# A change to a kernel

A Trainium2 kernel in raw Bass. Each change is traced through the code before it is run; then its result is given, and at the end why.

## The inputs

From the reference program:

~~~python
kernel_name = 'mk_perceiver_d1_seqx_r8_3adc09'
~~~

The reference program's inputs, by name, type and shape:

~~~text
x: float32 [128, 32, 128]
ctx_1024: float32 [128, 257, 128]
mask_Bx1xSxS2_bf0: bool [128, 1, 32, 257]
L0_xattn_wq_w: float32 [128, 128]
L0_xattn_wq_b: float32 [128]
L0_xattn_wk_w: float32 [128, 128]
L0_xattn_wk_b: float32 [128]
L0_xattn_wv_w: float32 [128, 128]
L0_xattn_wv_b: float32 [128]
L0_xattn_wo_w: float32 [128, 128]
L0_xattn_wo_b: float32 [128]
L0_xattn_ln_g: float32 [128]
L0_xattn_ln_b: float32 [128]
L0_attn_Wq: float32 [128, 128]
L0_attn_bq: float32 [128]
L0_attn_Wk: float32 [128, 128]
L0_attn_bk: float32 [128]
L0_attn_Wv: float32 [128, 128]
L0_attn_bv: float32 [128]
L0_attn_Wpos: float32 [128, 128]
L0_attn_Wout: float32 [128, 128]
L0_attn_bout: float32 [128]
L0_attn_u_bias: float32 [16, 8]
L0_attn_v_bias: float32 [16, 8]
L0_attn_ln_gamma: float32 [128]
L0_attn_ln_beta: float32 [128]
L0_ffn_router_w: float32 [128, 8]
L0_ffn_router_b: float32 [8]
L0_ffn_routed_w1: float32 [8, 128, 64]
L0_ffn_routed_w3: float32 [8, 128, 64]
L0_ffn_routed_w2: float32 [8, 64, 128]
L0_ffn_shared_w1: float32 [2, 128, 64]
L0_ffn_shared_w3: float32 [2, 128, 64]
L0_ffn_shared_w2: float32 [2, 64, 128]
~~~

## The kernel

This version passes the check below. Parts that the changes do not touch are left out, as marked.

~~~python
import math
import numpy as np
import concourse.bass as bass
from concourse import mybir
NB, S, D = 128, 32, 128
S2 = 257
ARENA = 13900
HEADS, HD = 16, 8
P = 128
BT = P // S
TILES = NB // BT
GT = 4
PR = 4
HG = P // S
POS = 2 * S - 1
EXPERTS, HID, SHARED = 8, 64, 2
FR, FS = EXPERTS * HID, SHARED * HID
FF = FR + FS
CHUNKS = FF // P
EPS = 1e-5
DK = float(np.float32(np.sqrt(np.float16(HD))) + np.float32(1e-8))
GW = D + 1
OW = 36
WEIGHT_BLOCKS = [
# ... lines 25 to 31 left out
ROW_BLOCKS = [("xbv", D), ("xbo", D), ("ln_g", D), ("ln_b", D), ("abv", D), ("abo", D), ("rb", EXPERTS)]
def offsets(blocks):
    at, out = 0, {}
    for name, n in blocks:
        out[name] = (at, n)
        at += n
    return out, at
WEIGHT_AT, WEIGHT_COLS = offsets(WEIGHT_BLOCKS)
ROW_AT, ROW_COLS = offsets(ROW_BLOCKS)
def perceiver_kernel(nc, x, ctx_main, ctx_last, mask, weights, rows, out, pos_scratch, v_scratch):
    f32 = mybir.dt.float32
    ALU = mybir.AluOpType
    ACT = mybir.ActivationFunctionType
    AX = mybir.AxisListType.X
    from contextlib import ExitStack
    ctx = ExitStack()
    with ctx:
        def sb(name, shape, dt=f32):
            return ctx.enter_context(nc.sbuf_tensor(name, shape, dt))
        def sem(name):
            return ctx.enter_context(nc.semaphore(name))
        w_sb = sb("w_sb", [P, WEIGHT_COLS])
        row_sb = sb("row_sb", [P, ROW_COLS])
        def W(name):
            at, n = WEIGHT_AT[name]
            return w_sb[:, at:at + n]
        def ROW(name):
            at, n = ROW_AT[name]
            return row_sb[:, at:at + n]
        x_all = sb("x_all", [P, TILES, D])
        q_all = sb("q_all", [P, NB, S])
        k_all = sb("k_all", [P, NB * S])
# ... lines 64 to 66 left out
        xbq_s, xbv_n, qu_b, qv_b = (cols[:, n:n + 1] for n in range(4))
        bk_heads = sb("bk_heads", [P, P])
        pos_blk = sb("pos_blk", [P, HEADS, POS])
        mask_sb = sb("mask_sb", [P, S * S2 // 4])
        pos_st = mask_sb[:, 0:PR * HEADS * S].rearrange("p (r n) -> p r n", r=PR)
        flag = sb("flag", [P, 2])
        flag_tile = sb("flag_tile", [P, TILES])
        k_blk = sb("k_blk", [P, 2, HEADS, GT * P])
        v_blk = sb("v_blk", [P, 2, BT, HG, OW])
        arena = sb("arena", [P, ARENA])
        def phase():
            at = [0]
            def part(name, shape):
                n = int(np.prod(shape[1:]))
                assert at[0] + n <= ARENA, name
                flat = arena[0:shape[0], at[0]:at[0] + n]
                at[0] += n
                names = [f"d{k}" for k in range(len(shape) - 1)]
                if len(names) == 1:
                    return flat
                return flat.rearrange(f"p ({' '.join(names)}) -> p {' '.join(names)}", **dict(zip(names[1:], shape[2:])))
            return part
# ... lines 89 to 117 left out
        xn = cross_part("xn", [P, 2, D])
        xnt = cross_part("xnt", [P, 2, P])
        v_st = cross_part("v_st", [P, 2, D])
        qv = sb("qv", [P, 2, NB])
        pos_sb = attend_part("pos_sb", [P, 2, GT, HEADS * S])
        v_rep = attend_part("v_rep", [P, 2, GT * BT, D])
        qu = attend_part("qu", [P, 2, P])
        sc = attend_part("sc", [P, 2, HEADS * S])
        mx = attend_part("mx", [P, 2, HEADS])
        z_sb = attend_part("z_sb", [P, 2, HEADS * S])
        e_sb = attend_part("e_sb", [P, 2, HEADS * S])
        et = attend_part("et", [P, 2, HG, P])
        rden = attend_part("rden", [P, 2, HG, HG])
        cn = attend_part("cn", [P, 2, D])
        cnt = attend_part("cnt", [P, 2, P])
# ... lines 133 to 152 left out
        bank = [ctx.enter_context(nc.psum_tensor(f"bank{n}", [P, 512], f32)) for n in range(8)]
# ... lines 154 to 171 left out
        v_stored = [sem("v_stored0"), sem("v_stored1")]
        qv_done, p_ps, p_done = sem("qv_done"), sem("p_ps"), sem("p_done")
        pos_stored = [sem(f"pos_stored{r}") for r in range(PR)]
        pos_in = [sem("pos_in0"), sem("pos_in1")]
        vrep_in = [sem("vrep_in0"), sem("vrep_in1")]
        kblk_in = [sem("kblk_in0"), sem("kblk_in1")]
        vblk_done, xb_done, qu_done, s_ps, sc_done, mx_done, z_done, e_done = (
            sem(n) for n in ("vblk_done", "xb_done", "qu_done", "s_ps", "sc_done", "mx_done", "z_done", "e_done"))
        et_ps, et_done, o_ps, rden_done, cn_done, cnt_ps, cnt_done, a_ps, x_att = (
            sem(n) for n in ("et_ps", "et_done", "o_ps", "rden_done", "cn_done", "cnt_ps", "cnt_done", "a_ps", "x_att"))
# ... lines 182 to 190 left out
        out_tok = out.rearrange("(t b) s d -> t (b s) d", b=BT)
        def at(buf, t):
            return buf[:, bass.ds(t, 1), :].rearrange("p o n -> p (o n)")
        def dram_at(ap, t):
            return ap[bass.ds(t, 1)].rearrange("o p n -> (o p) n")
        def pipeline(eng, step, depth, unroll=2):
            peel = -(-depth // unroll) * unroll
            for i in range(peel):
                step(i, i % unroll, lambda k, i=i: i >= k)
            with eng.Fori(0, (TILES - peel) // unroll) as turn:
                for n in range(unroll):
                    step(unroll * turn + (peel + n), n, lambda k: True)
            for i in range(TILES, TILES + depth):
                step(i, i % unroll, lambda k, i=i: i - k < TILES)
        def rounds(eng, body, total, ring=2):
            for slot in range(ring):
                body(slot, slot, True)
            with eng.Fori(0, total // ring - 1) as turn:
                for slot in range(ring):
                    body(ring * turn + (ring + slot), slot, False)
        def loads_in(t, slot, n, ring=2):
            return t * (16 // ring * n) + (16 * n - 16 // ring * n * slot)
        def group_in(t, m, n):
            return (t - m) * (2 * n) + 16 * n
        def cap(count):
            return min(count, TILES) if isinstance(count, int) else count
        def is_step(i, n):
            return isinstance(i, int) and i == n
        block = ctx.enter_context(nc.Block())
        @block.sync
        def _(sp):
            sp.dma_start(x_all[:], x_tok).then_inc(x_in, 16)
            sp.dma_start(w_sb[:], weights).then_inc(weights_in, 16)
            sp.dma_start(row_sb[:], rows.partition_broadcast(P)).then_inc(weights_in, 16)
            def load_context(i, slot, on):
                if on(0):
                    if on(2):
                        sp.wait_ge(g_ps, 2 * i - 2)
                    sp.dma_start(c_sb[:, slot, :, :, 0:D], ctx_main[bass.ds(i, 1)].rearrange("o p b c d -> (o p) b c d")).then_inc(ctx_in[slot], 16)
                    sp.dma_start(cl_sb[:, slot, :, 0:D], ctx_last[bass.ds(i, 1)]).then_inc(ctx_in[slot], 16)
                if is_step(i, 1):
                    sp.dma_start(mask_sb[:].bitcast(mybir.dt.uint8), mask).then_inc(mask_in, 16)
                if on(8):
                    sp.wait_ge(v_done, i - 7)
                    sp.dma_start(dram_at(v_scratch, i - 8), v_st[:, slot, :]).then_inc(v_stored[slot], 16)
            sp.wait_ge(ones_set, 1)
            sp.wait_ge(last_ones_set, 1)
            pipeline(sp, load_context, 8)
            pos_tok = pos_scratch.rearrange("(t b) i n -> t (b i) n", b=BT)
            v_tok = v_scratch.rearrange("t (b j) d -> j (t b) d", b=BT)
            def store_position(i, slot):
                sp.wait_ge(p_done, i + 3)
                sp.dma_start(pos_scratch[:, bass.ds(i, 1), :].rearrange("b o n -> b (o n)"), pos_st[:, slot, :]).then_inc(pos_stored[slot], 16)
            def load_keys(g, slot, h):
                sp.dma_start(k_blk[HD * h:HD * h + HD, slot, h, :],
                             k_all[HD * h:HD * h + HD, bass.ds(g * (GT * P), GT * P)]).then_inc(kblk_in[slot], 16)
            def load_values(g, slot):
                for h in range(HG):
                    sp.dma_start(v_rep[S * h:S * h + S, slot, :, :], v_tok[:, bass.ds(g * (GT * BT), GT * BT), :]).then_inc(vrep_in[slot], 16)
            with sp.Fori(0, S // 2 // PR) as turn:
                for slot in range(PR):
                    store_position(PR * turn + slot, slot)
            sp.wait_ge(k_done, TILES)
            sp.wait_ge(zeros_set, 1)
            for i in range(S // 2, S):
                store_position(i, i % PR)
                load_keys(0, 0, i - S // 2)
            for s in range(2):
                sp.wait_ge(v_stored[s], 16 * TILES // 2)
            load_values(0, 0)
            for s in range(PR):
                sp.wait_ge(pos_stored[s], 16 * S // PR)
            sp.wait_ge(zeros_set, 2)
            def load_group(g, slot, first):
                if not first:
                    sp.wait_ge(sc_done, GT * g - GT)
                sp.dma_start(pos_sb[:, slot, :, :], pos_tok[bass.ds(g * GT, GT)].rearrange("t p n -> p t n")).then_inc(pos_in[slot], 16)
                if is_step(g, 0):
                    return
                if not first:
                    sp.wait_ge(s_ps, GT * g - GT)
                for h in range(HEADS):
                    load_keys(g, slot, h)
                if not first:
                    sp.wait_ge(vblk_done, GT * g - GT)
                load_values(g, slot)
            rounds(sp, load_group, TILES // GT)
            with sp.Fori(0, TILES // 2) as pair:
                for slot in range(2):
                    t = 2 * pair + slot
                    sp.wait_ge(x_out, t + 1)
                    sp.dma_start(dram_at(out_tok, t), at(x_all, t)).then_inc(out_stored[slot], 16)
            for s in range(2):
                sp.wait_ge(out_stored[s], 16 * TILES // 2)
        @block.gpsimd
        def _(pool):
# ... lines 287 to 292 left out
            def cross(i, slot, on):
# ... lines 294 to 297 left out
                if on(1):
                    pool.wait_ge(x1_done, i)
                    pool.tensor_tensor(at(x1b, i - 1), x1[:, other, :], ROW("xbo"), ALU.add).then_inc(x1b_done, 1)
                if on(4):
                    pool.wait_ge(ven_done, i - 3)
# ... lines 303 to 306 left out
                if on(5):
                    pool.wait_ge(yn_done, i - 4)
                    pool.tensor_tensor(fin[:, other, :], yn[:, other, :], ROW("ln_g"), ALU.mult).then_inc(fin_mul, 1)
                    pool.wait_ge(fin_mul, i - 4)
                    pool.tensor_tensor(fin2[:, other, :], fin[:, other, :], ROW("ln_b"), ALU.add).then_inc(fin_add, 1)
                    pool.wait_ge(fin_add, i - 4)
                    pool.tensor_tensor(at(x_all, i - 5), at(x_all, i - 5), fin2[:, other, :], ALU.add).then_inc(x_new, 1)
            pipeline(pool, cross, 6)
            for s in range(2):
                pool.memset(k_blk[:, s], 0.0).then_inc(zeros_set, 1)
            pool.wait_ge(ct_done, TILES)
            for s in range(2):
                pool.tensor_copy(v_blk[:, s, :, :, 32:OW].rearrange("p b g o -> p (b g) o"),
                                 W("ones4").unsqueeze(1).broadcast_to([P, BT * HG, 4])).then_inc(zeros_set, 1)
            pool.wait_ge(x_new, TILES)
            pool.wait_ge(xn_done, TILES)
            def spread(t, n, on):
                slot, group, r = n % 2, n // GT, n % GT
                if r == 0:
                    pool.wait_ge(vrep_in[group], group_in(t, n, HG))
                if on(2):
                    pool.wait_ge(o_ps, t - 1)
                pool.tensor_tensor(v_blk[:, slot, :, :, 0:32], v_rep[:, group, BT * r:BT * r + BT, :].rearrange("p b (g n) -> p b g n", g=HG),
                                   W("vmask").unsqueeze(1).unsqueeze(1).broadcast_to([P, BT, HG, 32]), ALU.mult).then_inc(vblk_done, 1)
                pool.tensor_tensor(at(x_all, t), at(x_all, t), ROW("abo"), ALU.add).then_inc(xb_done, 1)
            for t in range(2 * GT):
                spread(t, t, lambda k, t=t: t >= k)
            with pool.Fori(0, TILES // (2 * GT) - 1) as turn:
                for n in range(2 * GT):
                    spread(2 * GT * turn + (2 * GT + n), n, lambda k: True)
            def gate(i, slot, on):
                if on(0):
                    pool.wait_ge(ve3_done, i + 1)
                    pool.tensor_tensor(rs3[:, slot:slot + 1], ve3[:, slot:slot + 1], half[:], ALU.pow).then_inc(rs3_done, 1)
                if on(2):
                    pool.wait_ge(sg_done, i - 1)
                    pool.wait_ge(gates_done, i - 1)
                    pool.tensor_tensor(sgg[:, slot, :].rearrange("p (e n) -> p e n", e=EXPERTS), sg[:, slot, 0:FR].rearrange("p (e n) -> p e n", e=EXPERTS),
                                       gates[:, slot, :].unsqueeze(2).broadcast_to([P, EXPERTS, HID]), ALU.mult).then_inc(sgg_done, 1)
            pipeline(pool, gate, 2)
        @block.scalar
        def _(act):
            act.wait_ge(weights_in, 32)
            act.wait_ge(cols_set, 4)
            def cross(i, slot, on):
                if on(0):
                    act.wait_ge(xt_ps, i + 1)
                    act.activation(x1t[:, slot, :], bank[0][:, 0:P], ACT.Copy).then_inc(xt_done, 1)
                    if on(2):
                        act.wait_ge(vs_ps, i - 1)
                    act.wait_ge(g_ps, 2 * i + 1)
                    act.activation(g_sb[:, slot, 0:2, :], bank[2][:, 0:2 * GW].rearrange("p (b n) -> p b n", b=2), ACT.Copy).then_inc(g_done, 1)
                    if on(2):
                        act.wait_ge(c_ps, i - 1)
                    act.wait_ge(qt_ps, i + 1)
                    act.activation(qt[:, slot, :], bank[0][:, P:2 * P], ACT.Identity, bias=xbq_s, scale=1.0 / DK).then_inc(qt_done, 1)
                if on(5):
                    s = (slot + 1) % 2
# ... lines 365 to 367 left out
                    act.wait_ge(xnt_ps, i - 4)
                    act.activation(xnt[:, s, :], bank[7][:, 0:P], ACT.Identity, bias=W("beta"), scale=W("gamma")).then_inc(xnt_done, 1)
                if on(0):
                    act.wait_ge(g_ps, 2 * i + 2)
                    act.activation(g_sb[:, slot, 2:4, :], bank[3][:, 0:2 * GW].rearrange("p (b n) -> p b n", b=2), ACT.Copy).then_inc(g_done, 1)
                if on(5):
                    act.wait_ge(qk_ps, i - 4)
                    act.activation(q_all[:, bass.ds((i - 5) * BT, BT), :].rearrange("p b s -> p (b s)"), bank[7][:, P:2 * P], ACT.Copy).then_inc(q_done, 1)
                    act.activation(k_all[:, bass.ds((i - 5) * P, P)], bank[7][:, 2 * P:3 * P], ACT.Identity, bias=W("abk")).then_inc(k_done, 1)
            pipeline(act, cross, 7)
            act.wait_ge(q_done, TILES)
            with act.Fori(0, S // 2) as pair:
                for slot in range(2):
                    i = 2 * pair + slot
                    act.wait_ge(p_ps, i + 1)
                    act.activation(qv[:, slot, :], q_all[:, :, bass.ds(i, 1)].rearrange("p b o -> p (b o)"), ACT.Identity, bias=qv_b).then_inc(qv_done, 1)
            def attend(i, n, on):
                slot = n % 2
                if on(0):
                    if on(2):
                        act.wait_ge(s_ps, i - 1)
                    act.activation(qu[:, slot, :], q_all[:, bass.ds(i * BT, BT), :].rearrange("p b s -> p (b s)"), ACT.Identity, bias=qu_b).then_inc(qu_done, 1)
                if on(2):
                    act.wait_ge(z_done, i - 1)
                    if on(4):
                        act.wait_ge(et_ps, i - 3)
                    act.activation(e_sb[:, slot, :], z_sb[:, slot, :], ACT.Exp, scale=1.0 / math.sqrt(HD)).then_inc(e_done, 1)
                    act.wait_ge(et_ps, i - 1)
                    if on(4):
                        act.wait_ge(o_ps, i - 3)
                    act.activation(et[:, slot, :, :].rearrange("p g n -> p (g n)"), bank[2 + slot][:, :], ACT.Copy).then_inc(et_done, 1)
                if on(3):
                    s = (slot + 1) % 2
                    act.wait_ge(cnt_ps, i - 2)
                    if on(5):
                        act.wait_ge(a_ps, i - 4)
                    act.activation(cnt[:, s, :], bank[5][:, 0:P], ACT.Copy).then_inc(cnt_done, 1)
            pipeline(act, attend, 5)
            def feed(i, slot, on):
                if on(0):
                    act.wait_ge(x3t_ps, i + 1)
                    if on(2):
                        act.wait_ge(ffb_ps, i - 1)
                    act.activation(x3t[:, slot, :], bank[6][:, 0:P], ACT.Copy).then_inc(x3t_done, 1)
                if on(2):
                    act.wait_ge(ht_ps, i - 1)
                    if on(4):
                        act.wait_ge(f_ps, i - 3)
                    act.activation(ht[:, slot, 512:FF], bank[2 + 2 * slot][:, 2 * FS:3 * FS], ACT.Copy)
                    act.activation(ht[:, slot, 0:512], bank[3][:, :], ACT.Copy).then_inc(ht_done, 1)
                if on(0):
                    act.wait_ge(dz_done, i + 1)
                    act.activation(th[:, slot:slot + 1], dz[:, slot:slot + 1], ACT.Tanh, scale=0.5).then_inc(th_done, 1)
                    if on(2):
                        act.wait_ge(h_done, i - 1)
                        act.wait_ge(sgg_done, i - 1)
                    act.wait_ge(ab_ps, i + 1)
                    act.activation(sg[:, slot, 0:FR], bank[0][:, :], ACT.Silu)
                    act.wait_ge(ffb_ps, i + 1)
                    act.activation(sg[:, slot, FR:FF], bank[2 + 2 * slot][:, 0:FS], ACT.Silu).then_inc(sg_done, 1)
            pipeline(act, feed, 4)
        @block.vector
        def _(dve):
# ... lines 431 to 441 left out
            def moments(slot, src, stat, mv, ve, st_sem, mv_sem, ve_sem, count, scale, eps):
                dve.bn_stats(stat[:, slot, :], src).then_inc(st_sem, 1)
                dve.wait_ge(st_sem, count)
                dve.nop(nofuse=True)
                dve.bn_aggr(mv[:, slot, :], stat[:, slot, :]).then_inc(mv_sem, 1)
                dve.wait_ge(mv_sem, count)
                dve.tensor_scalar(ve[:, slot:slot + 1], mv[:, slot, 1:2], scale, eps, ALU.mult, ALU.add).then_inc(ve_sem, 1)
            def mask_flags():
                dve.wait_ge(mask_in, 16)
                dve.tensor_reduce(flag[:, 0:1], mask_sb[:].bitcast(mybir.dt.int32), AX, ALU.max).then_inc(flag_set, 1)
                dve.wait_ge(flag_set, 1)
                dve.tensor_scalar(flag[:, 1:2], flag[:, 0:1], 0.0, None, ALU.is_gt).then_inc(flag_set, 1)
                dve.wait_ge(flag_set, 2)
                dve.tensor_scalar(flag_tile[:], W("batch_tile"), flag[:, 1:2], None, ALU.mult).then_inc(ftile_set, 1)
            def mask_poison():
                dve.wait_ge(poison_sum, 1)
                dve.tensor_scalar(poison[:], bank[6][:, 0:TILES], -3.0e38, 3.0e38, ALU.mult, ALU.mult).then_inc(poison_set, 1)
                dve.wait_ge(poison_set, 1)
            def cross(i, slot, on):
# ... lines 461 to 490 left out
                if on(7):
                    dve.wait_ge(v_ps, i - 6)
                    if on(9):
                        dve.wait_ge(v_stored[other], loads_in(i - 9, other, 1))
                    dve.tensor_tensor(v_st[:, other, :], bank[6][:, P:2 * P], ROW("abv"), ALU.add).then_inc(v_done, 1)
                if on(2):
                    dve.wait_ge(t_ps, i - 1)
                    for b in range(BT):
                        dve.scalar_tensor_tensor(t_sb[:, slot, b, :], ROW("xbv"), g_sb[:, slot, b, D:GW],
                                                 bank[4][:, b * D:(b + 1) * D], ALU.mult, ALU.add).then_inc(t_done, 1)
                if on(3):
                    dve.wait_ge(c_ps, i - 2)
                    dve.wait_ge(rv_done, i - 2)
                    dve.tensor_tensor(ct_sb[:, other, :], bank[5][:, P:2 * P], rv_sb[:, other, :], ALU.add).then_inc(ct_done, 1)
                if on(2):
                    dve.wait_ge(vs_ps, i - 1)
                    dve.tensor_scalar(vs_sb[:, slot, :], bank[1][:, P:P + BT], xbv_n, None, ALU.add).then_inc(vs_done, 1)
                if on(4):
                    if on(6):
                        dve.wait_ge(fin_mul, i - 5)
                    dve.wait_ge(rsn_done, i - 3)
                    dve.tensor_scalar(yn[:, slot, :], y_sb[:, slot, :], mvn[:, slot, 0:1], rsn[:, slot:slot + 1], ALU.subtract, ALU.mult).then_inc(yn_done, 1)
                if on(2):
                    dve.wait_ge(vs_done, i - 1)
                    dve.wait_ge(r_ps, i - 1)
                    dve.tensor_tensor(rv_sb[:, slot, :].rearrange("p (b s) -> p b s", b=BT), bank[1][:, 0:P].rearrange("p (b s) -> p b s", b=BT),
                                      vs_sb[:, slot, :].unsqueeze(2).broadcast_to([P, BT, S]), ALU.mult).then_inc(rv_done, 1)
                if is_step(i, 2):
                    mask_flags()
            pipeline(dve, cross, 9)
            dve.sem_inc(p_done, 2)
            def keep_positions(i, slot, first):
                dve.wait_ge(p_ps, i + 3)
                if not first:
                    dve.wait_ge(pos_stored[slot], loads_in(i - PR, slot, 1, PR))
                dve.tensor_copy(pos_st[:, slot, :], bank[slot % 2][:, :]).then_inc(p_done, 1)
            rounds(dve, keep_positions, S, PR)
            def heads(ap):
                return ap.rearrange("p (h j) -> p h j", h=HEADS)
            def attend(i, n, on):
                slot, other = n % 2, (n + 1) % 2
                if on(0):
                    dve.wait_ge(s_ps, i + 1)
                    if n % GT == 0:
                        dve.wait_ge(pos_in[n // GT], group_in(i, n, 1))
                    dve.tensor_tensor(sc[:, slot, :], bank[slot][:, :], pos_sb[:, n // GT, n % GT, :], ALU.add).then_inc(sc_done, 1)
                if on(2):
                    dve.wait_ge(o_ps, i - 1)
                    dve.reciprocal(rden[:, slot, :, :], bank[4][:, 0:HG * OW].rearrange("p (g n) -> p g n", g=HG)[:, :, 32:OW]).then_inc(rden_done, 1)
                if on(0):
                    dve.wait_ge(sc_done, i + 1)
                    dve.tensor_reduce(mx[:, slot, :], heads(sc[:, slot, :]), AX, ALU.max).then_inc(mx_done, 1)
                if on(2):
                    dve.wait_ge(rden_done, i - 1)
                    if on(4):
                        dve.wait_ge(cnt_ps, i - 3)
                    dve.tensor_tensor(cn[:, slot, :].rearrange("p (g h n) -> p g h n", g=HG, h=HG),
                                      bank[4][:, 0:HG * OW].rearrange("p (g n) -> p g n", g=HG)[:, :, 0:32].rearrange("p g (h n) -> p g h n", h=HG),
                                      rden[:, slot, :, :].unsqueeze(3).broadcast_to([P, HG, HG, HD]), ALU.mult).then_inc(cn_done, 1)
                if on(0):
                    dve.wait_ge(mx_done, i + 1)
                    if on(2):
                        dve.wait_ge(e_done, i - 1)
                    dve.tensor_tensor(heads(z_sb[:, slot, :]), heads(sc[:, slot, :]),
                                      mx[:, slot, :].unsqueeze(2).broadcast_to([P, HEADS, S]), ALU.subtract).then_inc(z_done, 1)
                if on(3):
                    dve.wait_ge(a_ps, i - 2)
                    dve.wait_ge(xb_done, i - 2)
                    dve.tensor_tensor(at(x_all, i - 3), bank[6][:, 0:D], at(x_all, i - 3), ALU.add).then_inc(x_att, 1)
            pipeline(dve, attend, 4, 2 * GT)
            def feed(i, slot, on):
                other = (slot + 1) % 2
                L = lg[:, slot, :]
                mine = L.unsqueeze(2).broadcast_to([P, EXPERTS, EXPERTS])
                theirs = L.unsqueeze(1).broadcast_to([P, EXPERTS, EXPERTS])
                if on(5):
                    dve.wait_ge(f_ps, i - 4)
                    dve.tensor_tensor(at(x_all, i - 5), bank[5][:, 0:D], at(x_all, i - 5), ALU.add).then_inc(x_out, 1)
                if on(1):
                    if on(3):
                        dve.wait_ge(x3t_ps, i - 2)
                    dve.wait_ge(rs3_done, i)
                    dve.tensor_scalar(x3[:, other, :], at(x_all, i - 1), mv3[:, other, 0:1], rs3[:, other:other + 1], ALU.subtract, ALU.mult).then_inc(x3_done, 1)
                if on(2):
                    dve.wait_ge(lg_ps, i - 1)
                    dve.tensor_tensor(L, bank[6][:, P:P + EXPERTS], ROW("rb"), ALU.add).then_inc(lg_done, 1)
                if on(3):
                    if on(5):
# ... lines 579 to 581 left out
                if on(2):
                    dve.wait_ge(lg_done, i - 1)
                    dve.nop(nofuse=True)
                    dve.max(m8[:, slot, :], L).then_inc(m8_done, 1)
                    dve.tensor_tensor(cmp_eq[:, slot], theirs, mine, ALU.is_equal).then_inc(eq_done, 1)
                    dve.wait_ge(m8_done, i - 1)
# ... lines 588 to 627 left out
        def _(pe):
# ... lines 629 to 634 left out
            def cross(j, slot, on):
                other = (slot + 1) % 2
                def gram(half):
                    g = bank[2 + half]
                    for n in range(2):
                        b = 2 * half + n
                        o = g[:, n * GW:(n + 1) * GW]
                        mm(o, c_sb[:, slot, b, 0, 0:D], c_sb[:, slot, b, 0, :], start=True, stop=False)
                        mm(o, c_sb[:, slot, b, 1, 0:D], c_sb[:, slot, b, 1, :], start=False, stop=False)
                        last = mm(o, cl_sb[:, slot, b, 0:D], cl_sb[:, slot, b, :], start=False, stop=True)
                    last.then_inc(g_ps, 1)
# ... lines 646 to 674 left out
                if on(5):
# ... lines 676 to 679 left out
                    if on(6):
                        pe.wait_ge(v_done, j - 5)
                    mm(bank[6][:, P:2 * P], xnt[:, other, :], W("awv"), start=True, stop=True).then_inc(v_ps, 1)
                if on(1):
                    if on(2):
# ... lines 685 to 690 left out
                if on(0):
# ... lines 692 to 695 left out
                    last.then_inc(t_ps, 1)
                    mm(bank[1][:, P:P + BT], W("xwv"), g_sb[:, slot, :, D], start=True, stop=True).then_inc(vs_ps, 1)
                if on(1):
                    pe.wait_ge(m_done, j)
# ... lines 700 to 703 left out
                            last = mm(bank[5][r, P + S * b:P + S * b + S], m_sb[r, other, b, :], qt[r, other, S * b:S * b + S], start=True, stop=True)
                    last.then_inc(c_ps, 1)
            pipeline(pe, cross, 5)
            pe.sem_inc(p_ps, 2)
            pe.wait_ge(ct_done, TILES)
            with pe.Fori(0, S // 2) as pair:
                for slot in range(2):
                    i = 2 * pair + slot
                    pe.wait_ge(qv_done, i + 1)
                    pe.wait_ge(p_done, i + 1)
                    pe.nop(nofuse=True)
                    mm(bank[slot][:, :].rearrange("p (h j) -> p h j", h=HEADS), qv[:, slot, :], pos_blk[:, :, bass.ds((S - 1 - slot) - 2 * pair, S)],
                       start=True, stop=True).then_inc(p_ps, 1)
            pe.wait_ge(p_done, S + 2)
            pe.wait_ge(v_done, TILES)
            def attend(j, n, on):
                slot, other = n % 2, (n + 1) % 2
                if on(0):
                    pe.wait_ge(qu_done, j + 1)
                    if n % GT == 0:
                        pe.wait_ge(kblk_in[n // GT], group_in(j, n, HEADS))
                    if on(2):
                        pe.wait_ge(sc_done, j - 1)
                    for b in range(BT):
                        last = mm(bank[slot][S * b:S * b + S, :].rearrange("p (h j) -> p h j", h=HEADS), qu[:, slot, S * b:S * b + S],
                                  k_blk[:, n // GT, :, P * (n % GT) + S * b:P * (n % GT) + S * b + S], start=True, stop=True)
                    last.then_inc(s_ps, 1)
                if on(2):
                    pe.wait_ge(et_done, j - 1)
                    pe.wait_ge(vblk_done, j - 1)
                    if on(3):
                        pe.wait_ge(cn_done, j - 2)
                    for g in range(HG):
                        for b in range(BT):
                            last = mm(bank[4][S * b:S * b + S, g * OW:(g + 1) * OW], et[:, slot, g, S * b:S * b + S],
                                      v_blk[:, slot, b, g, :], start=True, stop=True)
                    last.then_inc(o_ps, 1)
                if on(1):
                    pe.wait_ge(e_done, j)
                    if on(3):
                        pe.wait_ge(et_done, j - 2)
                    for g in range(HG):
                        last = nc.tensor.transpose(bank[2 + other][:, g * P:(g + 1) * P], e_sb[:, other, g * P:(g + 1) * P], ident)
                    last.then_inc(et_ps, 1)
                if on(2):
                    pe.wait_ge(cn_done, j - 1)
                    if on(3):
                        pe.wait_ge(cnt_done, j - 2)
                    nc.tensor.transpose(bank[5][:, 0:P], cn[:, slot, :], ident).then_inc(cnt_ps, 1)
                if on(3):
                    pe.wait_ge(cnt_done, j - 2)
                    if on(4):
                        pe.wait_ge(x_att, j - 3)
                    mm(bank[6][:, 0:D], cnt[:, other, :], W("awo"), start=True, stop=True).then_inc(a_ps, 1)
            pipeline(pe, attend, 3, 2 * GT)
            pe.wait_ge(x_att, TILES)
            def feed(j, slot, on):
                if on(0):
                    pe.wait_ge(x3_done, j + 1)
                    if on(1):
                        pe.wait_ge(lg_done, j)
                    nc.tensor.transpose(bank[6][:, 0:P], x3[:, slot, :], ident).then_inc(x3t_ps, 1)
                if on(2):
                    pe.wait_ge(h_done, j - 1)
                    if on(3):
                        pe.wait_ge(ht_done, j - 2)
                    for c in range(CHUNKS):
                        o = bank[3][:, c * P:(c + 1) * P] if c < 4 else bank[2 + 2 * slot][:, 2 * FS:3 * FS]
                        last = nc.tensor.transpose(o, hh[:, slot, c * P:(c + 1) * P], ident)
                    last.then_inc(ht_ps, 1)
                if on(0):
                    pe.wait_ge(x3t_done, j + 1)
                    mm(bank[6][:, P:P + EXPERTS], x3t[:, slot, :], W("router"), start=True, stop=True).then_inc(lg_ps, 1)
                    if on(1):
                        pe.wait_ge(sg_done, j)
                    mm(bank[0][:, :], x3t[:, slot, :], W("w1")[:, 0:FR], start=True, stop=True).then_inc(ab_ps, 1)
                    mm(bank[1 + 6 * slot][:, :], x3t[:, slot, :], W("w3")[:, 0:FR], start=True, stop=True)
                    if on(2):
                        pe.wait_ge(ht_done, j - 1)
                    mm(bank[2 + 2 * slot][:, 0:FS], x3t[:, slot, :], W("w1")[:, FR:FF], start=True, stop=True)
                    mm(bank[2 + 2 * slot][:, FS:2 * FS], x3t[:, slot, :], W("w3")[:, FR:FF], start=True, stop=True).then_inc(ffb_ps, 1)
                if on(2):
                    pe.wait_ge(ht_done, j - 1)
                    if on(3):
                        pe.wait_ge(x_out, j - 2)
                    for c in range(CHUNKS):
                        last = mm(bank[5][:, 0:D], ht[:, slot, c * P:(c + 1) * P], W("w2")[:, c * D:(c + 1) * D],
                                  start=(c == 0), stop=(c == CHUNKS - 1))
                    last.then_inc(f_ps, 1)
            pipeline(pe, feed, 2)
def position_table():
    pos = np.arange(S, dtype=np.float32)[:, None]
    div = np.exp(np.arange(0, D, 2, dtype=np.float32) * np.float32(-math.log(10000.0) / D)).astype(np.float32)
    ang = pos * div
    plus = np.stack([np.sin(ang), np.cos(ang)], axis=-1).reshape(S, D)
    minus = np.stack([np.sin(-ang), np.cos(-ang)], axis=-1).reshape(S, D)
    return np.concatenate([plus[::-1], minus[1:]], axis=0).astype(np.float32)
# ... lines 801 to 816 left out
def kernel(**inputs):
# ... lines 818 to 820 left out
    X, A, F = "L0_xattn_", "L0_attn_", "L0_ffn_"
    def experts(name):
        return np.concatenate([a[F + "routed_" + name].transpose(1, 0, 2).reshape(D, FR),
                               a[F + "shared_" + name].transpose(1, 0, 2).reshape(D, FS)], axis=1)
# ... lines 825 to 847 left out
    args = [nc.dram_tensor(n, v.shape, mybir.dt.from_np(v.dtype), kind="ExternalInput").ap() for n, v in arrays.items()]
    out = nc.dram_tensor("out_x", (NB, S, D), f32, kind="ExternalOutput").ap()
    pos_scratch = nc.dram_tensor("pos_scratch", (NB, S, HEADS * S), f32, kind="Internal").ap()
    v_scratch = nc.dram_tensor("v_scratch", (TILES, P, D), f32, kind="Internal").ap()
    perceiver_kernel(nc, *args, out, pos_scratch, v_scratch)
    r = run_bass_kernel_spmd(nc, [arrays], core_ids=[0])
    return r.results[0]["out_x"]
~~~

## The check

Each version is built for the chip and then run in the instruction-level simulator with its race detector on. The run must end, and the outputs must be finite and agree with the reference within bounds. A version can fail by a data race, a semaphore race, a deadlock, NaN or inf, wrong values, a read of memory that it has not written, or a refusal by the build. The simulator fills memory that was never written with NaN and refuses most reads of bytes that still belong to an earlier tile.

## Change 1, to the kernel above

~~~diff
--- before.py
+++ after.py
@@ -118,7 +118,7 @@
         xn = cross_part("xn", [P, 2, D])
         xnt = cross_part("xnt", [P, 2, P])
         v_st = cross_part("v_st", [P, 2, D])
-        qv = sb("qv", [P, 2, NB])
+        qv = sb("qv", [P, PR, NB])
         pos_sb = attend_part("pos_sb", [P, 2, GT, HEADS * S])
         v_rep = attend_part("v_rep", [P, 2, GT * BT, D])
         qu = attend_part("qu", [P, 2, P])
@@ -172,9 +172,11 @@
         v_stored = [sem("v_stored0"), sem("v_stored1")]
         qv_done, p_ps, p_done = sem("qv_done"), sem("p_ps"), sem("p_done")
         pos_stored = [sem(f"pos_stored{r}") for r in range(PR)]
+        pos_first = [sem(f"pos_first{t}") for t in range(GT)]
         pos_in = [sem("pos_in0"), sem("pos_in1")]
         vrep_in = [sem("vrep_in0"), sem("vrep_in1")]
         kblk_in = [sem("kblk_in0"), sem("kblk_in1")]
+        kblk_soft = [sem("kblk_soft0"), sem("kblk_soft1")]
         vblk_done, xb_done, qu_done, s_ps, sc_done, mx_done, z_done, e_done = (
             sem(n) for n in ("vblk_done", "xb_done", "qu_done", "s_ps", "sc_done", "mx_done", "z_done", "e_done"))
         et_ps, et_done, o_ps, rden_done, cn_done, cnt_ps, cnt_done, a_ps, x_att = (
@@ -216,6 +218,9 @@
             return min(count, TILES) if isinstance(count, int) else count
         def is_step(i, n):
             return isinstance(i, int) and i == n
+        def load_keys(eng, g, slot, h, signal):
+            eng.dma_start(k_blk[HD * h:HD * h + HD, slot, h, :],
+                          k_all[HD * h:HD * h + HD, bass.ds(g * (GT * P), GT * P)]).then_inc(signal[slot], 16)
         block = ctx.enter_context(nc.Block())
         @block.sync
         def _(sp):
@@ -232,45 +237,44 @@
                     sp.dma_start(mask_sb[:].bitcast(mybir.dt.uint8), mask).then_inc(mask_in, 16)
                 if on(8):
                     sp.wait_ge(v_done, i - 7)
-                    sp.dma_start(dram_at(v_scratch, i - 8), v_st[:, slot, :]).then_inc(v_stored[slot], 16)
+                    sp.dma_start(v_scratch[:, bass.ds(i - 8, 1)].rearrange("j o b d -> b j (o d)"), v_st[:, slot, :]).then_inc(v_stored[slot], 16)
             sp.wait_ge(ones_set, 1)
             sp.wait_ge(last_ones_set, 1)
             pipeline(sp, load_context, 8)
             pos_tok = pos_scratch.rearrange("(t b) i n -> t (b i) n", b=BT)
-            v_tok = v_scratch.rearrange("t (b j) d -> j (t b) d", b=BT)
+            v_tok = v_scratch.rearrange("j t b d -> j (t b d)").unsqueeze(0)
             def store_position(i, slot):
-                sp.wait_ge(p_done, i + 3)
+                sp.wait_ge(p_done, i + 1 + PR)
                 sp.dma_start(pos_scratch[:, bass.ds(i, 1), :].rearrange("b o n -> b (o n)"), pos_st[:, slot, :]).then_inc(pos_stored[slot], 16)
-            def load_keys(g, slot, h):
-                sp.dma_start(k_blk[HD * h:HD * h + HD, slot, h, :],
-                             k_all[HD * h:HD * h + HD, bass.ds(g * (GT * P), GT * P)]).then_inc(kblk_in[slot], 16)
             def load_values(g, slot):
-                for h in range(HG):
-                    sp.dma_start(v_rep[S * h:S * h + S, slot, :, :], v_tok[:, bass.ds(g * (GT * BT), GT * BT), :]).then_inc(vrep_in[slot], 16)
+                sp.dma_start(v_rep[:, slot, :, :].rearrange("p b d -> p (b d)"),
+                             v_tok[:, :, bass.ds(g * (GT * BT * D), GT * BT * D)].broadcast_to([HG, S, GT * BT * D])).then_inc(vrep_in[slot], 16)
             with sp.Fori(0, S // 2 // PR) as turn:
                 for slot in range(PR):
                     store_position(PR * turn + slot, slot)
             sp.wait_ge(k_done, TILES)
             sp.wait_ge(zeros_set, 1)
-            for i in range(S // 2, S):
-                store_position(i, i % PR)
-                load_keys(0, 0, i - S // 2)
             for s in range(2):
                 sp.wait_ge(v_stored[s], 16 * TILES // 2)
             load_values(0, 0)
+            for i in range(S // 2, S):
+                store_position(i, i % PR)
+                load_keys(sp, 0, 0, i - S // 2, kblk_in)
             for s in range(PR):
                 sp.wait_ge(pos_stored[s], 16 * S // PR)
             sp.wait_ge(zeros_set, 2)
             def load_group(g, slot, first):
                 if not first:
                     sp.wait_ge(sc_done, GT * g - GT)
+                if is_step(g, 0):
+                    for t in range(GT):
+                        sp.dma_start(pos_sb[:, slot, t, :], pos_tok[t]).then_inc(pos_first[t], 16)
+                    return
                 sp.dma_start(pos_sb[:, slot, :, :], pos_tok[bass.ds(g * GT, GT)].rearrange("t p n -> p t n")).then_inc(pos_in[slot], 16)
-                if is_step(g, 0):
-                    return
                 if not first:
                     sp.wait_ge(s_ps, GT * g - GT)
-                for h in range(HEADS):
-                    load_keys(g, slot, h)
+                for h in range(HEADS if is_step(g, 1) else HEADS - GT):
+                    load_keys(sp, g, slot, h, kblk_in)
                 if not first:
                     sp.wait_ge(vblk_done, GT * g - GT)
                 load_values(g, slot)
@@ -323,17 +327,32 @@
             def spread(t, n, on):
                 slot, group, r = n % 2, n // GT, n % GT
                 if r == 0:
-                    pool.wait_ge(vrep_in[group], group_in(t, n, HG))
+                    pool.wait_ge(vrep_in[group], group_in(t, n, 1))
                 if on(2):
                     pool.wait_ge(o_ps, t - 1)
                 pool.tensor_tensor(v_blk[:, slot, :, :, 0:32], v_rep[:, group, BT * r:BT * r + BT, :].rearrange("p b (g n) -> p b g n", g=HG),
                                    W("vmask").unsqueeze(1).unsqueeze(1).broadcast_to([P, BT, HG, 32]), ALU.mult).then_inc(vblk_done, 1)
                 pool.tensor_tensor(at(x_all, t), at(x_all, t), ROW("abo"), ALU.add).then_inc(xb_done, 1)
+            def load_ahead(t, n):
+                slot = (n // GT + 1) % 2
+                if n % GT == 0:
+                    pool.wait_ge(s_ps, t)
+                load_keys(pool, (t - n % GT) // GT + 1 if isinstance(t, int) else turn_group + n // GT + 1, slot, HEADS - GT + n % GT, kblk_soft)
             for t in range(2 * GT):
                 spread(t, t, lambda k, t=t: t >= k)
-            with pool.Fori(0, TILES // (2 * GT) - 1) as turn:
+                if t >= GT:
+                    load_ahead(t, t)
+            with pool.Fori(1, TILES // (2 * GT) - 1) as turn:
+                turn_group = 2 * turn
                 for n in range(2 * GT):
-                    spread(2 * GT * turn + (2 * GT + n), n, lambda k: True)
+                    t = 2 * GT * turn + n
+                    spread(t, n, lambda k: True)
+                    load_ahead(t, n)
+            for n in range(2 * GT):
+                t = TILES - 2 * GT + n
+                spread(t, n, lambda k: True)
+                if n < GT:
+                    load_ahead(t, n)
             def gate(i, slot, on):
                 if on(0):
                     pool.wait_ge(ve3_done, i + 1)
@@ -376,33 +395,33 @@
                     act.activation(k_all[:, bass.ds((i - 5) * P, P)], bank[7][:, 2 * P:3 * P], ACT.Identity, bias=W("abk")).then_inc(k_done, 1)
             pipeline(act, cross, 7)
             act.wait_ge(q_done, TILES)
-            with act.Fori(0, S // 2) as pair:
-                for slot in range(2):
-                    i = 2 * pair + slot
+            with act.Fori(0, S // PR) as turn:
+                for slot in range(PR):
+                    i = PR * turn + slot
                     act.wait_ge(p_ps, i + 1)
                     act.activation(qv[:, slot, :], q_all[:, :, bass.ds(i, 1)].rearrange("p b o -> p (b o)"), ACT.Identity, bias=qv_b).then_inc(qv_done, 1)
             def attend(i, n, on):
-                slot = n % 2
-                if on(0):
-                    if on(2):
-                        act.wait_ge(s_ps, i - 1)
-                    act.activation(qu[:, slot, :], q_all[:, bass.ds(i * BT, BT), :].rearrange("p b s -> p (b s)"), ACT.Identity, bias=qu_b).then_inc(qu_done, 1)
+                slot, other = n % 2, (n + 1) % 2
+                if on(3):
+                    act.wait_ge(et_ps, i - 2)
+                    if on(5):
+                        act.wait_ge(o_ps, i - 4)
+                    act.activation(et[:, other, :, :].rearrange("p g n -> p (g n)"), bank[2 + other][:, :], ACT.Copy).then_inc(et_done, 1)
                 if on(2):
                     act.wait_ge(z_done, i - 1)
                     if on(4):
                         act.wait_ge(et_ps, i - 3)
                     act.activation(e_sb[:, slot, :], z_sb[:, slot, :], ACT.Exp, scale=1.0 / math.sqrt(HD)).then_inc(e_done, 1)
-                    act.wait_ge(et_ps, i - 1)
-                    if on(4):
-                        act.wait_ge(o_ps, i - 3)
-                    act.activation(et[:, slot, :, :].rearrange("p g n -> p (g n)"), bank[2 + slot][:, :], ACT.Copy).then_inc(et_done, 1)
-                if on(3):
-                    s = (slot + 1) % 2
-                    act.wait_ge(cnt_ps, i - 2)
-                    if on(5):
-                        act.wait_ge(a_ps, i - 4)
-                    act.activation(cnt[:, s, :], bank[5][:, 0:P], ACT.Copy).then_inc(cnt_done, 1)
-            pipeline(act, attend, 5)
+                if on(4):
+                    act.wait_ge(cnt_ps, i - 3)
+                    if on(6):
+                        act.wait_ge(a_ps, i - 5)
+                    act.activation(cnt[:, slot, :], bank[5][:, 0:P], ACT.Copy).then_inc(cnt_done, 1)
+                if on(0):
+                    if on(2):
+                        act.wait_ge(s_ps, i - 1)
+                    act.activation(qu[:, slot, :], q_all[:, bass.ds(i * BT, BT), :].rearrange("p b s -> p (b s)"), ACT.Identity, bias=qu_b).then_inc(qu_done, 1)
+            pipeline(act, attend, 6)
             def feed(i, slot, on):
                 if on(0):
                     act.wait_ge(x3t_ps, i + 1)
@@ -518,12 +537,12 @@
                 if is_step(i, 2):
                     mask_flags()
             pipeline(dve, cross, 9)
-            dve.sem_inc(p_done, 2)
+            dve.sem_inc(p_done, PR)
             def keep_positions(i, slot, first):
-                dve.wait_ge(p_ps, i + 3)
+                dve.wait_ge(p_ps, i + 1 + PR)
                 if not first:
                     dve.wait_ge(pos_stored[slot], loads_in(i - PR, slot, 1, PR))
-                dve.tensor_copy(pos_st[:, slot, :], bank[slot % 2][:, :]).then_inc(p_done, 1)
+                dve.tensor_copy(pos_st[:, slot, :], bank[slot][:, :]).then_inc(p_done, 1)
             rounds(dve, keep_positions, S, PR)
             def heads(ap):
                 return ap.rearrange("p (h j) -> p h j", h=HEADS)
@@ -531,15 +550,27 @@
                 slot, other = n % 2, (n + 1) % 2
                 if on(0):
                     dve.wait_ge(s_ps, i + 1)
-                    if n % GT == 0:
-                        dve.wait_ge(pos_in[n // GT], group_in(i, n, 1))
+                    if isinstance(i, int) and i < GT:
+                        dve.wait_ge(pos_first[i], 16)
+                    elif n % GT == 0:
+                        dve.wait_ge(pos_in[n // GT], group_in(i, n, 1) - (16 if n < GT else 0))
                     dve.tensor_tensor(sc[:, slot, :], bank[slot][:, :], pos_sb[:, n // GT, n % GT, :], ALU.add).then_inc(sc_done, 1)
+                if on(4):
+                    dve.wait_ge(a_ps, i - 3)
+                    dve.wait_ge(xb_done, i - 3)
+                    dve.tensor_tensor(at(x_all, i - 4), bank[6][:, 0:D], at(x_all, i - 4), ALU.add).then_inc(x_att, 1)
+                if on(0):
+                    dve.wait_ge(sc_done, i + 1)
+                    dve.tensor_reduce(mx[:, slot, :], heads(sc[:, slot, :]), AX, ALU.max).then_inc(mx_done, 1)
                 if on(2):
                     dve.wait_ge(o_ps, i - 1)
                     dve.reciprocal(rden[:, slot, :, :], bank[4][:, 0:HG * OW].rearrange("p (g n) -> p g n", g=HG)[:, :, 32:OW]).then_inc(rden_done, 1)
                 if on(0):
-                    dve.wait_ge(sc_done, i + 1)
-                    dve.tensor_reduce(mx[:, slot, :], heads(sc[:, slot, :]), AX, ALU.max).then_inc(mx_done, 1)
+                    dve.wait_ge(mx_done, i + 1)
+                    if on(2):
+                        dve.wait_ge(e_done, i - 1)
+                    dve.tensor_tensor(heads(z_sb[:, slot, :]), heads(sc[:, slot, :]),
+                                      mx[:, slot, :].unsqueeze(2).broadcast_to([P, HEADS, S]), ALU.subtract).then_inc(z_done, 1)
                 if on(2):
                     dve.wait_ge(rden_done, i - 1)
                     if on(4):
@@ -547,16 +578,6 @@
                     dve.tensor_tensor(cn[:, slot, :].rearrange("p (g h n) -> p g h n", g=HG, h=HG),
                                       bank[4][:, 0:HG * OW].rearrange("p (g n) -> p g n", g=HG)[:, :, 0:32].rearrange("p g (h n) -> p g h n", h=HG),
                                       rden[:, slot, :, :].unsqueeze(3).broadcast_to([P, HG, HG, HD]), ALU.mult).then_inc(cn_done, 1)
-                if on(0):
-                    dve.wait_ge(mx_done, i + 1)
-                    if on(2):
-                        dve.wait_ge(e_done, i - 1)
-                    dve.tensor_tensor(heads(z_sb[:, slot, :]), heads(sc[:, slot, :]),
-                                      mx[:, slot, :].unsqueeze(2).broadcast_to([P, HEADS, S]), ALU.subtract).then_inc(z_done, 1)
-                if on(3):
-                    dve.wait_ge(a_ps, i - 2)
-                    dve.wait_ge(xb_done, i - 2)
-                    dve.tensor_tensor(at(x_all, i - 3), bank[6][:, 0:D], at(x_all, i - 3), ALU.add).then_inc(x_att, 1)
             pipeline(dve, attend, 4, 2 * GT)
             def feed(i, slot, on):
                 other = (slot + 1) % 2
@@ -704,30 +725,37 @@
                             last = mm(bank[5][r, P + S * b:P + S * b + S], m_sb[r, other, b, :], qt[r, other, S * b:S * b + S], start=True, stop=True)
                     last.then_inc(c_ps, 1)
             pipeline(pe, cross, 5)
-            pe.sem_inc(p_ps, 2)
+            pe.sem_inc(p_ps, PR)
             pe.wait_ge(ct_done, TILES)
-            with pe.Fori(0, S // 2) as pair:
-                for slot in range(2):
-                    i = 2 * pair + slot
+            with pe.Fori(0, S // PR) as turn:
+                for slot in range(PR):
+                    i = PR * turn + slot
                     pe.wait_ge(qv_done, i + 1)
                     pe.wait_ge(p_done, i + 1)
                     pe.nop(nofuse=True)
-                    mm(bank[slot][:, :].rearrange("p (h j) -> p h j", h=HEADS), qv[:, slot, :], pos_blk[:, :, bass.ds((S - 1 - slot) - 2 * pair, S)],
+                    mm(bank[slot][:, :].rearrange("p (h j) -> p h j", h=HEADS), qv[:, slot, :], pos_blk[:, :, bass.ds((S - 1 - slot) - PR * turn, S)],
                        start=True, stop=True).then_inc(p_ps, 1)
-            pe.wait_ge(p_done, S + 2)
+            pe.wait_ge(p_done, S + PR)
             pe.wait_ge(v_done, TILES)
             def attend(j, n, on):
                 slot, other = n % 2, (n + 1) % 2
                 if on(0):
                     pe.wait_ge(qu_done, j + 1)
                     if n % GT == 0:
-                        pe.wait_ge(kblk_in[n // GT], group_in(j, n, HEADS))
+                        pe.wait_ge(kblk_in[n // GT], (j - n) * (2 * (HEADS - GT)) + 16 * HEADS)
+                        if not isinstance(j, int) or j >= 2 * GT:
+                            pe.wait_ge(kblk_soft[n // GT], (j - n) * (2 * GT))
                     if on(2):
                         pe.wait_ge(sc_done, j - 1)
                     for b in range(BT):
                         last = mm(bank[slot][S * b:S * b + S, :].rearrange("p (h j) -> p h j", h=HEADS), qu[:, slot, S * b:S * b + S],
                                   k_blk[:, n // GT, :, P * (n % GT) + S * b:P * (n % GT) + S * b + S], start=True, stop=True)
                     last.then_inc(s_ps, 1)
+                if on(3):
+                    pe.wait_ge(cn_done, j - 2)
+                    if on(4):
+                        pe.wait_ge(cnt_done, j - 3)
+                    nc.tensor.transpose(bank[5][:, 0:P], cn[:, other, :], ident).then_inc(cnt_ps, 1)
                 if on(2):
                     pe.wait_ge(et_done, j - 1)
                     pe.wait_ge(vblk_done, j - 1)
@@ -738,6 +766,11 @@
                             last = mm(bank[4][S * b:S * b + S, g * OW:(g + 1) * OW], et[:, slot, g, S * b:S * b + S],
                                       v_blk[:, slot, b, g, :], start=True, stop=True)
                     last.then_inc(o_ps, 1)
+                if on(3):
+                    pe.wait_ge(cnt_done, j - 2)
+                    if on(4):
+                        pe.wait_ge(x_att, j - 3)
+                    mm(bank[6][:, 0:D], cnt[:, other, :], W("awo"), start=True, stop=True).then_inc(a_ps, 1)
                 if on(1):
                     pe.wait_ge(e_done, j)
                     if on(3):
@@ -745,16 +778,6 @@
                     for g in range(HG):
                         last = nc.tensor.transpose(bank[2 + other][:, g * P:(g + 1) * P], e_sb[:, other, g * P:(g + 1) * P], ident)
                     last.then_inc(et_ps, 1)
-                if on(2):
-                    pe.wait_ge(cn_done, j - 1)
-                    if on(3):
-                        pe.wait_ge(cnt_done, j - 2)
-                    nc.tensor.transpose(bank[5][:, 0:P], cn[:, slot, :], ident).then_inc(cnt_ps, 1)
-                if on(3):
-                    pe.wait_ge(cnt_done, j - 2)
-                    if on(4):
-                        pe.wait_ge(x_att, j - 3)
-                    mm(bank[6][:, 0:D], cnt[:, other, :], W("awo"), start=True, stop=True).then_inc(a_ps, 1)
             pipeline(pe, attend, 3, 2 * GT)
             pe.wait_ge(x_att, TILES)
             def feed(j, slot, on):
@@ -848,7 +871,7 @@
     args = [nc.dram_tensor(n, v.shape, mybir.dt.from_np(v.dtype), kind="ExternalInput").ap() for n, v in arrays.items()]
     out = nc.dram_tensor("out_x", (NB, S, D), f32, kind="ExternalOutput").ap()
     pos_scratch = nc.dram_tensor("pos_scratch", (NB, S, HEADS * S), f32, kind="Internal").ap()
-    v_scratch = nc.dram_tensor("v_scratch", (TILES, P, D), f32, kind="Internal").ap()
+    v_scratch = nc.dram_tensor("v_scratch", (S, TILES, BT, D), f32, kind="Internal").ap()
     perceiver_kernel(nc, *args, out, pos_scratch, v_scratch)
     r = run_bass_kernel_spmd(nc, [arrays], core_ids=[0])
     return r.results[0]["out_x"]
~~~

### Trace

1. Hunks in diff order.
- `qv`: 2 to 4 slots, 1 KiB more per partition.
- New semaphores `pos_first[0..3]` and `kblk_soft[0..1]`; `load_keys` becomes shared.
- sp: `v_scratch` store and load get a new layout; `store_position` wait is `i + 1 + PR`; `load_values(0, 0)` moves ahead of stores 16..31; group 0 of `pos_sb` becomes four DMAs; 12 heads per group from g=2 on.
- Pool: `vrep_in` count 1; `load_ahead` issues heads 12..15; its loop is restructured.
- act: position loop in fours; attend reordered, depth 6.
- dve: `p_done` seed PR, reads `bank[slot]`; attend reordered; x_att one trip later.
- pe: seed PR, banks 0..3; `kblk_soft` wait; transpose of `cn` one trip later.
- `v_scratch` shape (S, TILES, BT, D).

2. Position ring. Seeds are 4 and 4. act at i=0..3 passes `p_ps` 1..4; i=4 needs 5, so matmul 0 has finished with `qv` slot 0. pe at i=4 needs `p_done` 5, so copy 0 has left bank 0. dve needs `p_ps >= i+5`, matmul i complete; sp needs `p_done >= i+5`, copy i complete. Last: i=31, 36 = 4+32, equal to `pe.wait_ge(p_done, S + PR)`. The table offset is `31 - slot - 4*turn`; turn 7, slot 3 gives 0, and 0+32 stays inside 63.

3. Are banks 2 and 3 free when the position matmuls begin? pe waits `ct_done` 32; ct needs c_ps, which follows t_ps and the `g_sb` copies out of banks 2 and 3. An unseen user of these banks for y or xn would also have to be finished: `qv_done >= 1` follows `act.wait_ge(q_done, TILES)`, and q comes through xnt and the new x. Only k and v remain, in banks 7 and 6. Attend transposes into banks 2 and 3 only after `p_done` 36.

4. `v_scratch`. The store pairs partition p = 32b+j with `[j, t, b, :]`: dims b=4, j=32, d=128, 16384 elements against `v_st`'s 128 x 128. The load flattens (t b d) to 16384, takes 2048 at g*2048 and repeats over four h: partition 32h+j receives token j for 16 (t, b) pairs. That equals the old contents. Max start is 7*2048, end 16384. Merging `(o d)` with o of size 1 resembles the existing `(b o)` merge of strided `q_all`. The two sides differ in rank, [4,32,128] against [128,128] and [4,32,2048] against [128,2048]; element order and counts agree, and no multi-partition step appears on the SBUF side. The Trainium skill page on DMA warns of such steps in SBUF, which this arrangement keeps on the DRAM side. Whether the builder wants equal ranks is not printed, so a residual risk remains.

5. Does the early `load_values(0, 0)` hit live arena bytes? Before it sp passed `p_done >= 20` (store 15), `k_done` 32, `zeros_set` 1 and both `v_stored` at 256. `p_done` past its seed puts dve's cross behind; p_ps covers pe and act. Pool's last cross addition precedes x_new, xn, xnt and k, so `k_done` covers it. `v_st` readers are covered by `v_stored`. Closed by those four waits.

6. `pos_sb` counts. Tiles 0..3 each wait their own `pos_first` 16. Slot 1: i=4 waits 16, i=12 waits 8*2+16=32, groups 1 and 3. Slot 0: i=8 waits 32-16=16, first delivered by group 2; i=24 waits 64-16=48, groups 2, 4, 6. Equal.

7. Keys. `kblk_in[0]`: 16 DMAs = 256 for g=0, then 192 each. pe at j=8 waits 8*24+256=448; at j=24, 832 = 256+3*192. Slot 1: j=12, n=4 waits 448. `kblk_soft`: j=8 waits 64, j=12,n=4 waits 64, j=24 waits 192.
Pool: t=4..7 load group 2 slot 0, heads 12..15, after `s_ps >= 4`. Fori turns 1, 2: t=8..11 give group 2+0+1=3, slot 1, after s_ps 8; t=12..15 group 4, slot 0, after 12; turn 2 gives 5 and 6. Tail t=24..27 gives 7, slot 1, after 24. Groups 2..7 each appear once. Each wait means the slot's previous group has been multiplied. Zeroing of the slot is also behind it, since s_ps follows `kblk_in`, issued after `zeros_set`. A new group's increments follow the s_ps that comes after pe's earlier wait, so a count cannot be filled by two groups.

8. Can Pool and pe block each other? pe at j=8 needs Pool's load in t=7; spread(7) needs `o_ps >= 6`, o(5), issued in pe trip 7, which needs `vblk_done` 6, spread(5). Later groups repeat that with 4 more each. `load_ahead(4)` needs s(3), already behind o(2), which spread(4) awaited.

9. `vrep_in`: one DMA per group; t=8 waits 32, t=24 waits 64, t=28,n=4 waits 64: four groups per slot. Reloading waits `vblk_done >= 4g-4`, all reads of the slot done.

10. Attend buffer reuse.
- act: et(i-3) waits et_ps(i-3) and o(i-5); parity `other` matches. e(i-2) waits T(i-4). cnt(i-4) waits its transpose and a(i-6). qu(i) waits s(i-2).
- pe: cnt transpose(j-3) reads `cn[:, other]`, waits cn(j-3) and cnt(j-4), so bank 5 is free. o(j-2) waits cn(j-3), bank 4 free. a(j-3) waits x_att(j-4), bank 6 free. T(j-1) waits et(j-3), bank 2+other free.
- dve: cn(i-2) waits transpose(i-4); z(i) waits e(i-2); x_att(i-4) waits a and xb of i-4.

11. Cycle test at trip i. dve sc(i) needs s(i), hence all of pe trip i-1. That needs et(i-3), e(i-2) and cnt(i-4) in act trip i, which need z(i-2), T(i-3) and the transpose early in pe i-1; it also needs x_att(i-5) from dve trip i-1. dve x_att(i-4) needs a(i-4), pe i-1. dve rden(i-2) needs o(i-2) in pe i, which needs et(i-2), first in act trip i+1, after T(i-2) in pe i-1. pe's a(i-3) needs cnt(i-3) in act i+1 (z(i-1) is past) and x_att(i-4), which dve reaches before rden. T(i-1) needs e(i-1), act i+1. Every edge goes backwards.

12. Ends. act depth 6: peel 0..5, Fori 13 turns to 31, tail to 37; cnt(31) falls at 35. pe peel 8, tail 32..34: transpose and a(31) at 34. dve tail 32..35: x_att(31) at 35. pe's feed still waits x_att 32. Feed arena aliases are partly unseen; dve's x_att(31) already lies behind a(31) and xb(31).

13. Space grows 1 KiB in `qv`; the total cannot be formed from printed lines. Pool DMAs touch SBUF only, legal for its queue.

14. Weighing: counts, slots, banks and order all close. The riskiest new access is Pool's key load into a slot pe reads, closed by `pool.wait_ge(s_ps, t)` and the `kblk_soft` wait. The remaining doubts are the unequal-rank DMAs and the unseen space total. The forecast is a pass.

Verdict before the run: it passes the check (chance of passing: 85 in 100).

### Result

The version passed the check.

## Why change 1 passed

A near version failed with a semaphore race:

~~~text
SemaphoreRace: DVE (I-2259) waits for semaphore $170 pos_in0 >= 16, which can be met by SP (I-260) (incremented it to 16) and also by SP (I-263) (incremented it to 64): on hardware the wait may pass after either.
~~~

From that version to this one (the hunks that bear on the fault; 5 others are left out):

~~~diff
--- before.py
+++ after.py
@@ -173,7 +173,9 @@
         qv_done, p_ps, p_done = sem("qv_done"), sem("p_ps"), sem("p_done")
         pos_stored = [sem(f"pos_stored{r}") for r in range(PR)]
+        pos_first = [sem(f"pos_first{t}") for t in range(GT)]
         pos_in = [sem("pos_in0"), sem("pos_in1")]
         vrep_in = [sem("vrep_in0"), sem("vrep_in1")]
         kblk_in = [sem("kblk_in0"), sem("kblk_in1")]
+        kblk_soft = [sem("kblk_soft0"), sem("kblk_soft1")]
         vblk_done, xb_done, qu_done, s_ps, sc_done, mx_done, z_done, e_done = (
             sem(n) for n in ("vblk_done", "xb_done", "qu_done", "s_ps", "sc_done", "mx_done", "z_done", "e_done"))
@@ -267,5 +269,5 @@
                 if is_step(g, 0):
                     for t in range(GT):
-                        sp.dma_start(pos_sb[:, slot, t, :], pos_tok[t]).then_inc(pos_in[slot], 16)
+                        sp.dma_start(pos_sb[:, slot, t, :], pos_tok[t]).then_inc(pos_first[t], 16)
                     return
                 sp.dma_start(pos_sb[:, slot, :, :], pos_tok[bass.ds(g * GT, GT)].rearrange("t p n -> p t n")).then_inc(pos_in[slot], 16)
@@ -550,7 +552,7 @@
                     dve.wait_ge(s_ps, i + 1)
                     if isinstance(i, int) and i < GT:
-                        dve.wait_ge(pos_in[0], 16 * i + 16)
+                        dve.wait_ge(pos_first[i], 16)
                     elif n % GT == 0:
-                        dve.wait_ge(pos_in[n // GT], group_in(i, n, 1) + (16 * (GT - 1) if n < GT else 0))
+                        dve.wait_ge(pos_in[n // GT], group_in(i, n, 1) - (16 if n < GT else 0))
                     dve.tensor_tensor(sc[:, slot, :], bank[slot][:, :], pos_sb[:, n // GT, n % GT, :], ALU.add).then_inc(sc_done, 1)
                 if on(4):
~~~

The place most open to a break is group 0 of `pos_sb`, now loaded by four DMAs while the Vector engine consumes it tile by tile.

In the near version all four signalled `pos_in[slot]`, and the Vector engine waited `16 * i + 16`. The message names that pair: `pos_in0 >= 16` "can be met by SP (I-260)" and also by SP (I-263), likely the first and last of the four. Those DMAs run together and complete in no fixed order, so 16 does not say that tile 0 has landed. The message gives the checker's rule. The skill page on DMA gives the chip's: two DMAs in flight must not share a semaphore whose intermediate value is trusted.

`.then_inc(pos_first[t], 16)` with `dve.wait_ge(pos_first[i], 16)` gives each wait one possible source. Later groups still share `pos_in`, but safely. Group 4 is issued after `sc_done` 12, and sc(11) lies behind the wait of 16 at i=8. Group 3 is issued after 8, behind the wait at i=4. The `- (16 if n < GT else 0)` drops group 0 from slot 0: 16 at i=8, 48 at i=24, for groups 2, 4, 6.

The trace in hindsight. The forecast was right. Step 6 decided the case: one `pos_first` per tile and matching counts for both slots. It ends on "Equal" and never shows that a later group cannot fill an earlier wait; `sc_done`, at `GT * g - GT`, does that. Step 7 makes that argument for the keys. Recounted and agreeing: 448 and 832, 64 and 192, 20 and 36, 32 and 64, and tail trips 34, 35 and 37. Steps 3, 5 and 12 lean partly on left-out lines of `cross`, `feed` and the arena. The pass settles the unequal-rank DMAs and the space total for the build and simulator only; on a chip they are not run.

To carry over. When one load is split into several DMAs consumed piece by piece, check that each partial wait has its own semaphore if the DMAs are in flight together, and that the next use of a shared one is issued only after the earlier wait has passed or after the increments that wait counted have arrived.
